# A change to a kernel

A Trainium2 kernel in raw Bass. Each change is traced through the code before it is run; then its result is given, and at the end why.

## The inputs

From the reference program:

~~~python
kernel_name = 'mk_prb_d1_jaxref_r8_f8fe02'
_drawn_inputs = setup_inputs
def setup_inputs(seed: int=0):
    np.random.seed(seed)
    _w = jnp.asarray
    def _L0_attn_setup():
        import jax, jax.numpy as jnp
        import numpy as np
        B, N, D = (2, 1024, 128)
        H = 16
        HD = D // H
        EPS = 1e-06
        def _feature_map(a):
            return jax.nn.elu(a) + 1.0
        key = jax.random.key(seed)
        ks = jax.random.split(key, 5)
        scale = 1.0 / np.sqrt(D)
        return {'x': jax.random.normal(ks[0], (B, N, D), dtype=jnp.float32), 'Wq': jax.random.normal(ks[1], (D, D), dtype=jnp.float32) * scale, 'Wk': jax.random.normal(ks[2], (D, D), dtype=jnp.float32) * scale, 'Wv': jax.random.normal(ks[3], (D, D), dtype=jnp.float32) * scale, 'Wo': jax.random.normal(ks[4], (D, D), dtype=jnp.float32) * scale}
    _L0_attn_in = _L0_attn_setup()
    def _L0_ffn_setup():
        import jax, jax.numpy as jnp
        import numpy as np
        E, D, F = (8, 128, 512)
        B, S = (4, 256)
        def _layernorm(x, g, b, eps=1e-05):
            mu = jnp.mean(x, axis=-1, keepdims=True)
            var = jnp.var(x, axis=-1, keepdims=True)
            return (x - mu) * jax.lax.rsqrt(var + eps) * g + b
        key = jax.random.key(seed)
        ks = jax.random.split(key, 5)
        return {'input_features': jax.random.normal(ks[0], (B, S, D), jnp.float32), 'centroids': jax.random.normal(ks[1], (E, D), jnp.float32) * 0.1, 'ln_g': jnp.ones((E, D), jnp.float32), 'ln_b': jnp.zeros((E, D), jnp.float32), 'w1': jax.random.normal(ks[2], (E, F, D), jnp.float32) * (1.0 / np.sqrt(D).astype(np.float32)), 'b1': jnp.zeros((E, F), jnp.float32), 'w2': jax.random.normal(ks[3], (E, D, F), jnp.float32) * (1.0 / np.sqrt(F).astype(np.float32)), 'b2': jnp.zeros((E, D), jnp.float32)}
    _L0_ffn_in = _L0_ffn_setup()
    _d = {'L0_attn_x': _L0_attn_in['x'], 'L0_attn_Wq': _L0_attn_in['Wq'], 'L0_attn_Wk': _L0_attn_in['Wk'], 'L0_attn_Wv': _L0_attn_in['Wv'], 'L0_attn_Wo': _L0_attn_in['Wo'], 'L0_ffn_centroids': _L0_ffn_in['centroids'], 'L0_ffn_ln_g': _L0_ffn_in['ln_g'], 'L0_ffn_ln_b': _L0_ffn_in['ln_b'], 'L0_ffn_w1': _L0_ffn_in['w1'], 'L0_ffn_b1': _L0_ffn_in['b1'], 'L0_ffn_w2': _L0_ffn_in['w2'], 'L0_ffn_b2': _L0_ffn_in['b2']}
    _x0 = _d['L0_attn_x']
    _d['L0_attn_x'] = jax.random.normal(jax.random.fold_in(jax.random.key(seed), 1), (16, 256, 128), dtype=_x0.dtype)
    del _x0
    return _d
def setup_inputs(seed=0):
    import zlib
    import numpy as np
    out = dict(_drawn_inputs(seed))
    spreads = {'L0_ffn_ln_g': (1.0, 0.2),
     'L0_ffn_ln_b': (0.0, 0.276),
     'L0_ffn_b1': (0.0, 0.284),
     'L0_ffn_b2': (0.0, 0.1)}
    factors = {'L0_attn_Wq': 7.135, 'L0_attn_Wk': 3.773}
    for name, (base, spread) in spreads.items():
        noise = np.random.default_rng([zlib.crc32(name.encode()), seed]).standard_normal(out[name].shape)
        drawn = base * np.exp(spread * noise) if base else spread * noise
        out[name] = jnp.asarray(drawn.astype(out[name].dtype))
    for name, factor in factors.items():
        out[name] = (out[name] * factor).astype(out[name].dtype)
    return out
~~~

## The kernel

This version passes the check below. Parts that the changes do not touch are left out, as marked.

~~~python
import concourse.bass as bass
from concourse import mybir
from contextlib import ExitStack
def linear_attention_and_routed_experts(
    nc, x_dram, wq_dram, wk_dram, wv_dram, wo_dram, cent_dram, g_dram, b_dram, w1_dram, b1_dram, w2_dram, b2_dram, out_dram,
):
    f32, bf16, f16, i32 = mybir.dt.float32, mybir.dt.bfloat16, mybir.dt.float16, mybir.dt.int32
    ALU = mybir.AluOpType
    ACT = mybir.ActivationFunctionType
    AX = mybir.AxisListType
    P = 128
    NB, NS, D = x_dram.shape
    NTOK = NB * NS
    NT = NTOK // P
    TB = NS // P
    _, FC, E = b1_dram.shape
    F = FC * P
    H = 16
    HD = D // H
    KVW = D + H
    NSTEP = NT + E - 1
    ZW = D + 4
    AT_C, AT_ALPHA = D, D + 1
    EPS_LN, EPS_ATT = 1e-5, 1e-6
    CHUNK = (0, 8, 20, 32)
    NCH = len(CHUNK) - 1
    TC = 12
    X_FIRST = 4
    TG = 4
    XN_ACT = (3, 2, 1)
    CHOOSE = (0, 16, 28, 32)
    STORES = 4
    NG = NT // TG
    LAG = 1
    V_BANKS = 3
    K_BANKS = 4
    TOKENS_AT = 10
    KV_PER_BANK = 3
    AHEAD = 4
    W1_RING = 8
    PARTS = 4
    TH = NT // PARTS
    PER_WORD = 3
    TURN = 3
    LOOK = 3
    ZT_RING = 3
    FFN_AT = NB
    G_TWO = (2, 5, 8, 11, 14)
    S_TWO = (3, 6)
    LATE = 3
    LATE_AT = 14
    PIECES = 8
    TP = NT // PIECES
    TO_TILES = 1.5 * P * 2.0 ** 23
    WORDS = NSTEP // PER_WORD
    assert D == P and TB == 2 and NSTEP == WORDS * PER_WORD and 8 * NT <= 256 and E == 8
    x_t = x_dram.rearrange("b (p j) d -> p b j d", p=P)
    out_t = out_dram.rearrange("b (p j) d -> p b j d", p=P)
    z_dram = nc.dram_tensor("z_rows", (NTOK, ZW), f32, kind="Internal").ap()
    z_t = z_dram.rearrange("(b p j) d -> p b j d", p=P, j=TB)
    out_rows = out_dram.rearrange("b n d -> (b n) d")
    ctx = ExitStack()
    with ctx:
        def sb(name, shape, dt=f32):
            return ctx.enter_context(nc.sbuf_tensor(name, shape, dt))
        def sem(name):
            return ctx.enter_context(nc.semaphore(name))
        bank = [ctx.enter_context(nc.psum_tensor(f"bank{i}", [P, 512], f32)) for i in range(8)]
        RANKS, TOKENS, KV = 7, 7, (5, 6, 4, 5, 6, 4)
        ZT, HT = 0, 5
        wq, wk, wo = (sb(n, [P, D]) for n in ("wq", "wk", "wo"))
        cent_wv = sb("cent_wv", [P, E + D])
        ln_g, ln_b = sb("ln_g", [P, E]), sb("ln_b", [P, E])
# ... lines 74 to 78 left out
        before = sb("before", [P, P], bf16)
# ... lines 80 to 82 left out
        tile_start = sb("tile_start", [P, NT, NT], f16)
        start_row = sb("start_row", [P, NT], bf16)
        token_no = sb("token_no", [P, NT])
        token_half = sb("token_half", [P, NT], f16)
        rank_e = sb("rank_e", [P, E, NT])
        ones_f = sb("ones_f", [P, E * NT])
        reach = sb("reach", [P, NSTEP, E - 1])
        step_8 = sb("step_8", [1, NSTEP])
        step_pos = sb("step_pos", [P, NSTEP])
        place_in_word = sb("place_in_word", [1, PER_WORD])
        x = sb("x", [P, NT, D])
        xn = sb("xn", [P, NT, ZW])
        rows = sb("rows", [P, NT, ZW])
        xnT = sb("xnT", [P, NT * P])
        stats = sb("stats", [P, NT, 6])
        ms_a, ms_b = sb("ms_a", [P, 3, TC]), sb("ms_b", [P, 2, TC])
        mean = sb("mean", [P, NT])
        var_e = sb("var_e", [P, 2, NT])
        std = sb("std", [P, 2, NT])
        nw_a, nw_b = sb("nw_a", [P, 2, TC]), sb("nw_b", [P, 2, TC])
        rinv = sb("rinv", [P, 2, TC])
        rstd = sb("rstd", [P, 2, NT])
        shift = sb("shift", [P, NT])
        spread = sb("spread", [P, NT])
        warm = sb("warm", [P, 1])
# ... lines 108 to 119 left out
        tile_val = sb("tile_val", [P, NT, NT], f16)
        token_at = sb("token_at", [P, NT], i32)
        starts = sb("starts", [P, E - 1])
        past = sb("past", [P, NSTEP, E - 1])
        ex_f, row_pos, row_ex, own = (sb(n, [P, NSTEP]) for n in ("ex_f", "row_pos", "row_ex", "own"))
        code = sb("code", [1, NSTEP])
        code_p = sb("code_p", [1, NSTEP])
        word_f, word = sb("word_f", [1, WORDS]), sb("word", [1, WORDS], i32)
        v_all = sb("v_all", [P, NT, E + KVW])
        feat_k = sb("feat_k", [P, NT, D])
        w1_now = feat_k
        kv_all = sb("kv_all", [P, NB, KVW])
        k_neg, k_exp = sb("k_neg", [P, 2, TB * P]), sb("k_exp", [P, K_BANKS, TB * P])
        q_neg, q_exp = k_neg, k_exp
        feat_q = sb("feat_q", [P, 2, TB * P])
        den, rden = sb("den", [P, TB, H]), sb("rden", [P, TB, H])
        heads = sb("heads", [P, 2, TB, D])
        headsT = sb("headsT", [P, 2, TB * P])
        base_late = sb("base_late", [P, LATE, D])
        scaled = sb("scaled", [P, TURN, D])
        rowsT = xn
        zT = sb("zT", [P, ZT_RING, P])
        hT = sb("hT", [P, 2, F])
        weight = sb("weight", [P, 2, 1])
        y_own = sb("y_own", [P, 2, D])
        x_first_in = sem("x_first_in")
        x_in = [sem(f"x_in{c}") for c in range(NCH)]
        cent_wv_in, small_in, bias_in, attw_in, w2_in = (sem(n) for n in ("cent_wv_in", "small_in", "bias_in", "attw_in", "w2_in"))
        w1_in = [sem(f"w1_in{i}") for i in range(W1_RING)]
        z_out = sem("z_out")
        gather_in = [sem(f"gather_in{i}") for i in range(AHEAD)]
        base_in = [sem(f"base_in{i}") for i in range(LATE)]
        late_ready = sem("late_ready")
        base_out = sem("base_out")
        y_out = sem("y_out")
        const_step, const_ready, ident_ready = sem("const_step"), sem("const_ready"), sem("ident_ready")
        aug_ready, rows_ready, lane_full, starts_full = (
            sem(n) for n in ("aug_ready", "rows_ready", "lane_full", "starts_full"))
        stat_done, chain, var_ready, std_ready = sem("stat_done"), sem("chain"), sem("var_ready"), sem("std_ready")
        xn_by_dve, xn_by_act, rstd_ready = sem("xn_by_dve"), sem("xn_by_act"), sem("rstd_ready")
        xt_done, xnT_ready = sem("xt_done"), sem("xnT_ready")
        route, max_ready, sig_exp, chosen_ready, meta_ready = (
            sem(n) for n in ("route", "max_ready", "sig_exp", "chosen_ready", "meta_ready"))
        ranks_done, tok_done, index_ready, expert_ready = (sem(n) for n in ("ranks_done", "tok_done", "index_ready", "expert_ready"))
        lane_ready, tile_val_ready, own_ready = sem("lane_ready"), sem("tile_val_ready"), sem("own_ready")
        v_done, v_copied = sem("v_done"), sem("v_copied")
        k_done, k_neg_ready, k_exp_ready, k_summed, kv_done, kv_ready = (
            sem(n) for n in ("k_done", "k_neg_ready", "k_exp_ready", "k_summed", "kv_done", "kv_ready"))
        q_done, q_neg_ready, q_exp_ready, q_ready = (sem(n) for n in ("q_done", "q_neg_ready", "q_exp_ready", "q_ready"))
        num_done, den_ready, rden_ready, heads_ready = (sem(n) for n in ("num_done", "den_ready", "rden_ready", "heads_ready"))
        ht_done, ht_copied, att_done, base_ready = (sem(n) for n in ("ht_done", "ht_copied", "att_done", "base_ready"))
        scaled_ready = sem("scaled_ready")
        turn_done, rowsT_ready, zt_ready, h_done, h_ready, y_done, y_own_ready, weight_ready, y_ready = (
            sem(n) for n in ("turn_done", "rowsT_ready", "zt_ready", "h_done", "h_ready", "y_done", "y_own_ready", "weight_ready", "y_ready"))
        block = ctx.enter_context(nc.Block(no_gpsimd_drain=True))
        def chunk_of(t):
            return [t < end for end in CHUNK[1:]].index(True)
        def wait_for(eng, s, n):
            if n > 0:
                eng.wait_ge(s, n)
        def hidden_bank(s):
            return 3 - s % 2
        def y_bank(s):
            return 7 - s % 2
        def q_bank(b):
            return bank[1 if b % 2 else 3]
        def num_bank(b):
            return bank[4 if b % 2 else 7]
        def out_bank(b):
            return bank[{NB - 3: 1, NB - 2: 4, NB - 1: 1}.get(b, 2 if b % 2 else 6)]
        def w1_place(s):
            return w1_now[:, s % W1_RING * FC:(s % W1_RING + 1) * FC, :]
        def one(v, i):
            return v[:, bass.ds(i, 1), 0:D].rearrange("p a d -> p (a d)")
        class Steps:
            def __init__(self, eng):
                self.eng, self.loaded = eng, {}
            def word(self, s):
                w = s // PER_WORD
                if w not in self.loaded:
                    self.loaded[w] = self.eng.value_load(word[0:1, w:w + 1], min_val=0, max_val=256 ** PER_WORD - 1)
                return self.loaded[w], 8 * (s % PER_WORD)
            def expert(self, s):
                v, at = self.word(s)
                return (v >> at) & 7 if at else v & 7
            def tile(self, s):
                v, at = self.word(s)
                return (v >> (at + 3)) & 31
        @block.sync
        def _(sp):
            def load_x(first_t, last_t):
                pairs = slice(first_t // TB, last_t // TB)
                return sp.dma_start(x[:, first_t:last_t, :].rearrange("p (b j) d -> p b j d", j=TB), x_t[:, pairs, :, :])
            load_x(0, X_FIRST).then_inc(x_first_in, 16)
            for c in range(NCH):
                load_x(X_FIRST if c == 0 else CHUNK[c], CHUNK[c + 1]).then_inc(x_in[c], 16)
            sp.dma_start(cent_wv[:, 0:E], cent_dram).then_inc(cent_wv_in, 16)
            sp.dma_start(cent_wv[:, E:E + D], wv_dram).then_inc(cent_wv_in, 16)
            for dst, src in ((wk, wk_dram), (wq, wq_dram), (wo, wo_dram)):
                sp.dma_start(dst[:, :], src).then_inc(attw_in, 16)
            for dst, src in ((ln_g, g_dram), (ln_b, b_dram)):
                sp.dma_start(dst[:, :], src).then_inc(small_in, 16)
            sp.dma_start(b1[:, :, :], b1_dram).then_inc(bias_in, 16)
            sp.dma_start(b2[:, :], b2_dram.rearrange("e d -> (e d)").partition_broadcast(P)).then_inc(bias_in, 16)
            sp.dma_start(w2[:, :], w2_dram).then_inc(w2_in, 16)
            sp.wait_ge(aug_ready, 2)
            sp.wait_ge(meta_ready, 2)
            sp.wait_ge(xn_by_act, NG)
            sp.wait_ge(xn_by_dve, NG)
            for c in range(STORES):
                pairs = slice(c * NB // STORES, (c + 1) * NB // STORES)
                part = slice(c * NT // STORES, (c + 1) * NT // STORES)
                sp.dma_start(z_t[:, pairs, :, :], xn[:, part, :].rearrange("p (b j) d -> p b j d", j=TB)).then_inc(z_out, 16)
            def fetch_w1(s):
                e = steps.expert(s)
                wait_for(sp, h_done, s - W1_RING + 1)
                sp.dma_start(w1_place(s).rearrange("p c d -> p (c d)"), w1_dram[:, bass.ds(e * F, F)]).then_inc(w1_in[s % W1_RING], 16)
            def store_base(c):
                part = slice(c * TP, (c + 1) * TP)
                sp.wait_ge(base_ready, (c + 1) * TP // TB)
                sp.dma_start(out_t[:, c * TP // TB:(c + 1) * TP // TB, :, :],
                             x[:, part, :].rearrange("p (b j) d -> p b j d", j=TB)).then_inc(base_out, 16)
            sp.wait_ge(expert_ready, 1)
            sp.wait_ge(kv_done, NB)
            steps = Steps(sp)
            for s in range(W1_RING):
                fetch_w1(s)
            for c in range(PIECES):
                store_base(c)
            for s in range(W1_RING, NSTEP):
                fetch_w1(s)
            sp.wait_ge(base_out, 16 * PIECES)
            sp.wait_ge(y_out, 16 * NT)
        @block.gpsimd
        def _(pool):
# ... lines 255 to 260 left out
            g.memset(before[:, :], 1.0).then_inc(const_step, 1)
            pool.wait_ge(const_step, 3)
            g.affine_select(out=ident[:, :], in_=ident[:, :], compare_op=ALU.not_equal, fill=1.0, base=0,
                            pattern=[[-1, P]], channel_multiplier=1).then_inc(ident_ready, 1)
            for col, shape in ((head_mask[:, 0:D], [0, HD]), (head_mask[:, D:KVW], [0, 1])):
                pat = [[-HD, H], shape]
                v = col.rearrange("p (h j) -> p h j", h=H)
                g.affine_select(out=v, in_=v, compare_op=ALU.is_ge, fill=0.0, base=0,
                                pattern=pat, channel_multiplier=1).then_inc(const_step, 1)
            pool.wait_ge(const_step, 5)
            for col, shape in ((head_mask[:, 0:D], [0, HD]), (head_mask[:, D:KVW], [0, 1])):
                v = col.rearrange("p (h j) -> p h j", h=H)
# ... lines 273 to 278 left out
            g.memset(ones_f[:, :], 1.0).then_inc(const_ready, 1)
            g.memset(upto[:, 0:1], 0.0).then_inc(const_ready, 1)
            g.iota(token_no[:, :], pattern=[[NS, NB], [1, TB]], base=-(NTOK // 2), channel_multiplier=TB, **fine).then_inc(const_ready, 1)
            g.iota(reach[:, :, :], pattern=[[P, NSTEP], [-P, E - 1]], base=0, channel_multiplier=0, **fine).then_inc(const_ready, 1)
            g.iota(step_8[:, :], pattern=[[8, NSTEP]], base=0, channel_multiplier=0, **fine).then_inc(const_ready, 1)
            g.iota(step_pos[:, :], pattern=[[P, NSTEP]], base=0, channel_multiplier=1, **fine).then_inc(const_ready, 1)
            for j in range(PER_WORD):
                g.memset(place_in_word[:, j:j + 1], float(256 ** j)).then_inc(const_ready, 1)
            g.memset(v_all[:, :, E + D:E + KVW], 1.0).then_inc(aug_ready, 1)
            g.memset(xn[:, :, AT_ALPHA + 1:ZW], 0.0).then_inc(aug_ready, 1)
            def gather(t):
                wait_for(pool, gather_in[t % AHEAD], 16 * (t // AHEAD))
                g.indirect_dma_start(
                    out=rows[:, t, :], out_offset=None, in_=z_dram,
                    in_offset=bass.IndirectOffsetOnAxis(ap=token_at[:, t:t + 1], axis=0),
                ).then_inc(gather_in[t % AHEAD], 16)
            def gather_base(i):
                g.indirect_dma_start(
                    out=base_late[:, i, :], out_offset=None, in_=out_rows,
                    in_offset=bass.IndirectOffsetOnAxis(ap=token_at[:, NT - LATE + i:NT - LATE + i + 1], axis=0),
                ).then_inc(base_in[i], 16)
            def scatter_added(t):
                pool.wait_ge(y_ready, min(t + E, NSTEP))
                g.indirect_dma_start(
                    out=out_rows, out_offset=bass.IndirectOffsetOnAxis(ap=token_at[:, t:t + 1], axis=0),
                    in_=rows[:, t, 0:D], in_offset=None, compute_op=ALU.add,
                ).then_inc(y_out, 16)
            def scatter_whole(t):
                pool.wait_ge(y_ready, min(t + E, NSTEP))
                g.indirect_dma_start(
                    out=out_rows, out_offset=bass.IndirectOffsetOnAxis(ap=token_at[:, t:t + 1], axis=0),
                    in_=rows[:, t, 0:D], in_offset=None,
                ).then_inc(y_out, 16)
            for b in range(NB):
                pool.wait_ge(k_exp_ready, b + 1)
                two = feat_k[:, TB * b:TB * (b + 1), :].rearrange("p j d -> p (j d)")
                g.tensor_tensor(two, two, k_exp[:, b % K_BANKS, :], ALU.add).then_inc(k_summed, 1)
            pool.wait_ge(z_out, 16 * STORES)
            pool.wait_ge(index_ready, 1)
            gather(0)
            gathers = iter(range(1, NT))
            for b in range(NB):
                pool.wait_ge(q_done, b + 1)
                gather(next(gathers))
                if b in G_TWO:
                    pool.wait_ge(num_done, b)
                    gather(next(gathers))
            for s in range(E):
                pool.wait_ge(h_done, s + 1)
                gather(next(gathers))
                if s in S_TWO:
                    pool.wait_ge(turn_done, s + LOOK + 2)
                    gather(next(gathers))
            pool.wait_ge(base_out, 16 * PIECES)
            for t in range(NT - LATE):
                scatter_added(t)
                if 0 <= t - LATE_AT < LATE:
                    gather_base(t - LATE_AT)
            for t in range(NT - LATE, NT):
                scatter_whole(t)
        @block.scalar
        def _(act):
            a = nc.scalar
            def sqrt_of(c):
                part = slice(CHUNK[c], CHUNK[c + 1])
                act.wait_ge(var_ready, c + 1)
                a.activation(std[:, :, part], var_e[:, :, part], ACT.Sqrt).then_inc(std_ready, 1)
            def copy_xnT(gr):
                act.wait_ge(xt_done, gr + 1)
                a.activation(xnT[:, gr * TG * P:(gr + 1) * TG * P], bank[gr % 2][:, :], ACT.Copy).then_inc(xnT_ready, 1)
            def normalise(gr):
                act.wait_ge(rstd_ready, chunk_of(gr * TG) + 1)
                for t in range(gr * TG, gr * TG + XN_ACT[chunk_of(gr * TG)]):
                    last = a.activation(xn[:, t, 0:D], x[:, t, :], ACT.Identity, bias=shift[:, t:t + 1], scale=rstd[:, 0, t:t + 1])
                last.then_inc(xn_by_act, 1)
            def expand_lanes():
                act.wait_ge(rows_ready, 1)
                a.activation(lane_neg[:, :, :], lane_row[:, :].unsqueeze(2).to_broadcast([P, P, NT]), ACT.Copy).then_inc(lane_full, 1)
            def copy_v(b):
                act.wait_ge(v_done, b + 1)
                a.activation(v_all[:, TB * b:TB * (b + 1), 0:E + D],
                             bank[2 + b % V_BANKS][:, 0:TB * (E + D)].rearrange("p (j d) -> p j d", j=TB), ACT.Copy).then_inc(v_copied, 1)
            act.wait_ge(rows_ready, 1)
            a.activation(warm[:, :], lane_row[:, 0:1], ACT.Sqrt)
            expand_lanes()
# ... lines 364 to 373 left out
            for gr in range(2, NG + LAG):
# ... lines 375 to 381 left out
                for j in range(TG // TB):
                    copy_v((gr - LAG) * TG // TB + j)
            act.wait_ge(max_ready, len(CHOOSE) - 1)
            a.activation(alpha_e[:, :], aff_max[:, :], ACT.Exp, scale=-1.0).then_inc(sig_exp, 1)
            def exp_of_k(b):
                part, neg = b % K_BANKS, b % 2
                act.wait_ge(k_done, b + 1)
                wait_for(act, k_summed, b - K_BANKS + 1)
                a.activation(k_neg[:, neg, :], bank[part][:, 0:TB * P], ACT.Relu, scale=-1.0).then_inc(k_neg_ready, 1)
                a.activation(feat_k[:, TB * b:TB * (b + 1), :].rearrange("p j d -> p (j d)"), bank[part][:, 0:TB * P], ACT.Relu)
                act.wait_ge(k_neg_ready, b + 1)
                a.activation(k_exp[:, part, :], k_neg[:, neg, :], ACT.Exp, scale=-1.0).then_inc(k_exp_ready, 1)
            for b in range(NB):
                exp_of_k(b)
            def exp_of_q(b, par):
                act.wait_ge(q_done, b + 1)
                wait_for(act, q_ready, b - 1)
                a.activation(q_neg[:, par, :], q_bank(b)[:, 0:TB * P], ACT.Relu, scale=-1.0).then_inc(q_neg_ready, 1)
                act.wait_ge(q_neg_ready, b + 1)
                a.activation(q_exp[:, par, :], q_neg[:, par, :], ACT.Exp, scale=-1.0).then_inc(q_exp_ready, 1)
            def copy_headsT(b, par):
                act.wait_ge(ht_done, b + 1)
                a.activation(headsT[:, par, :], bank[HT][:, 0:TB * P], ACT.Copy).then_inc(ht_copied, 1)
            def hidden(s, par, e):
                act.wait_ge(h_done, s + 1)
                for c in range(FC):
                    last = a.activation(hT[:, par, c * P:(c + 1) * P], bank[hidden_bank(s)][:, c * P:(c + 1) * P], ACT.Relu,
                                        bias=b1[:, c, bass.ds(e, 1)])
                last.then_inc(h_ready, 1)
            def copy_rowsT(t):
                act.wait_ge(turn_done, t + 1)
                a.activation(rowsT[:, t, 0:D], bank[ZT][:, 0:P], ACT.Copy).then_inc(rowsT_ready, 1)
            act.wait_ge(k_summed, NB - 2)
            act.wait_ge(bias_in, 16 * 2)
            act.wait_ge(expert_ready, 1)
            steps = Steps(act)
            steps.word(0)
            for j in range(FFN_AT + NSTEP):
                s = j - FFN_AT
                if j < NB:
                    exp_of_q(j, j % 2)
                if 0 <= s + LOOK < NT:
                    copy_rowsT(s + LOOK)
                if s >= 0:
                    hidden(s, s % 2, steps.expert(s))
# ... lines 427 to 431 left out
        def _(pe):
            t_ = nc.tensor
            pe.wait_ge(ident_ready, 1)
            def transpose_x(gr):
                pe.wait_ge(xn_by_dve, gr + 1)
                pe.wait_ge(xn_by_act, gr + 1)
                wait_for(pe, xnT_ready, gr - 1)
                for j in range(TG):
                    last = t_.transpose(bank[gr % 2][:, j * P:(j + 1) * P], xn[:, gr * TG + j, 0:D], ident[:, :])
                last.then_inc(xt_done, 1)
            def values(b):
                pe.wait_ge(xnT_ready, TB * b // TG + 1)
                wait_for(pe, v_copied, b - V_BANKS + 1)
                for j in range(TB):
                    t = TB * b + j
                    last = t_.matmul(bank[2 + b % V_BANKS][:, j * (E + D):(j + 1) * (E + D)], xnT[:, t * P:(t + 1) * P], cent_wv[:, :],
                                     start=True, stop=True)
                last.then_inc(v_done, 1)
# ... lines 450 to 458 left out
            def ranks():
                pe.wait_ge(const_ready, 6)
                pe.wait_ge(chosen_ready, 1)
                hot = chosen[:, :, :].rearrange("p e t -> p (e t)")
                t_.matmul(bank[RANKS][:, 0:E * NT], before[:, :], hot, start=True, stop=True)
                t_.matmul(bank[RANKS][:, E * NT:2 * E * NT], ones[:, :], hot, start=True, stop=True).then_inc(ranks_done, 1)
            def tokens():
                pe.wait_ge(tile_val_ready, 1)
                for t in range(NT):
                    if t % TH == 0:
                        pe.wait_ge(lane_ready, t // TH + 1)
                    last = t_.matmul(bank[TOKENS][:, 0:NT], lane_hot[:, :, t], tile_val[:, :, t],
                                     start=(t == 0), stop=(t == NT - 1))
                last.then_inc(tok_done, 1)
            def project_k(b):
                pe.wait_ge(xnT_ready, NG)
                wait_for(pe, k_exp_ready, b - K_BANKS + 1)
                if 2 <= b < K_BANKS:
                    pe.wait_ge(v_copied, NB)
                for j in range(TB):
                    t = TB * b + j
                    last = t_.matmul(bank[b % K_BANKS][:, j * P:(j + 1) * P], xnT[:, t * P:(t + 1) * P], wk[:, :], start=True, stop=True)
                last.then_inc(k_done, 1)
            def keys_values(b):
                pe.wait_ge(k_summed, b + 1)
                wait_for(pe, kv_ready, (b // KV_PER_BANK - len(KV) // 2 + 1) * KV_PER_BANK)
                at = b % KV_PER_BANK * KVW
                for j in range(TB):
                    last = t_.matmul(bank[KV[b // KV_PER_BANK]][:, at:at + KVW], feat_k[:, TB * b + j, :], v_all[:, TB * b + j, E:E + KVW],
                                     start=(j == 0), stop=(j == TB - 1))
                last.then_inc(kv_done, 1)
            def project_q(b):
                wait_for(pe, q_ready, b - 1)
                t_.matmul(q_bank(b)[:, 0:TB * P], wq[:, :], xnT[:, b * (TB * P):(b + 1) * (TB * P)], start=True, stop=True)\
                  .then_inc(q_done, 1)
            def num(b, par):
                pe.wait_ge(q_ready, b + 1)
                pe.wait_ge(kv_ready, NB)
                if b == 0:
                    pe.wait_ge(index_ready, 1)
                wait_for(pe, heads_ready, b - 1)
                for j in range(TB):
                    mm = t_.matmul(num_bank(b)[:, j * KVW:(j + 1) * KVW], feat_q[:, par, j * P:(j + 1) * P], kv_all[:, b, :],
                                   start=True, stop=True)
                mm.then_inc(num_done, 1)
            def turn_heads(b, par):
                pe.wait_ge(heads_ready, b + 1)
                wait_for(pe, ht_copied, b)
                for j in range(TB):
                    mm = t_.transpose(bank[HT][:, j * P:(j + 1) * P], heads[:, par, j, :], ident[:, :])
                mm.then_inc(ht_done, 1)
            def out_project(b, par):
                pe.wait_ge(ht_copied, b + 1)
                wait_for(pe, base_ready, b - 1)
                if b == NB - 2:
                    pe.wait_ge(heads_ready, NB)
                for j in range(TB):
                    mm = t_.matmul(out_bank(b)[:, j * D:(j + 1) * D], headsT[:, par, j * P:(j + 1) * P], wo[:, :],
                                   start=True, stop=True)
                mm.then_inc(att_done, 1)
            def turn_rows(t):
                pe.wait_ge(scaled_ready, t + 1)
                wait_for(pe, rowsT_ready, t)
                t_.transpose(bank[ZT][:, 0:P], scaled[:, t % TURN, :], ident[:, :]).then_inc(turn_done, 1)
            def hidden(s, par):
                pe.wait_ge(zt_ready, s + 1)
                pe.wait_ge(w1_in[s % W1_RING], 16 * (s // W1_RING + 1))
                if s == 1:
                    pe.wait_ge(base_ready, NB - 4)
                for c in range(FC):
                    last = t_.matmul(bank[hidden_bank(s)][:, c * P:(c + 1) * P], w1_now[:, s % W1_RING * FC + c, :], zT[:, s % ZT_RING, :],
                                     start=True, stop=True)
                last.then_inc(h_done, 1)
            def second(s, par, e):
                pe.wait_ge(h_ready, s + 1)
                wait_for(pe, y_own_ready, s - 1)
                if s == 0:
                    pe.wait_ge(heads_ready, NB - 1)
                if s == 1:
                    pe.wait_ge(base_ready, NB - 3)
                for c in range(FC):
                    last = t_.matmul(bank[y_bank(s)][:, 0:D], hT[:, par, c * P:(c + 1) * P],
                                     w2[:, bass.ds(e * (FC * D) + c * D, D)], start=(c == 0), stop=(c == FC - 1))
                last.then_inc(y_done, 1)
# ... lines 543 to 577 left out
        def _(dve):
            v_ = nc.vector
            def statistics(c):
                if c < NCH:
                    dve.wait_ge(x_in[c] if c else x_first_in, 16)
                    for t in range(CHUNK[c], CHUNK[c + 1]):
                        if t == X_FIRST:
                            dve.wait_ge(x_in[c], 16)
                        ins = v_.bn_stats(stats[:, t, :], x[:, t, :])
                        if t == CHUNK[c + 1] - 1:
                            ins.then_inc(stat_done, 1)
                        yield
            chained = [0]
            def step(ins, filling):
                chained[0] += 1
                ins.then_inc(chain, 1)
                next(filling, None)
                dve.wait_ge(chain, chained[0])
            def moments(c, filling):
# ... lines 597 to 607 left out
                v_.tensor_scalar(var_e[:, 0, part], var, 1.0, EPS_LN, ALU.mult, ALU.add)
                v_.tensor_scalar(var_e[:, 1, part], var, 1.0 + EPS_LN, EPS_LN * EPS_LN, ALU.mult, ALU.add).then_inc(var_ready, 1)
            def rsqrts(c, filling):
                part = slice(CHUNK[c], CHUNK[c + 1])
                n = CHUNK[c + 1] - CHUNK[c]
                dve.wait_ge(std_ready, c + 1)
                dve.wait_ge(var_ready, c + 1)
                step(v_.reciprocal(rinv[:, :, 0:n], std[:, :, part]), filling)
                step(v_.tensor_tensor(nw_a[:, :, 0:n], rinv[:, :, 0:n], rinv[:, :, 0:n], ALU.mult), filling)
                step(v_.tensor_tensor(nw_b[:, :, 0:n], nw_a[:, :, 0:n], var_e[:, :, part], ALU.mult), filling)
                step(v_.tensor_scalar(nw_a[:, :, 0:n], nw_b[:, :, 0:n], -0.5, 1.5, ALU.mult, ALU.add), filling)
                step(v_.tensor_tensor(rstd[:, :, part], rinv[:, :, 0:n], nw_a[:, :, 0:n], ALU.mult), filling)
                v_.scalar_tensor_tensor(shift[:, part], mean[:, part], -1.0, rstd[:, 0, part], ALU.mult, ALU.mult).then_inc(rstd_ready, 1)
            def normalise(c):
                for t in range(CHUNK[c], CHUNK[c + 1]):
                    if t % TG >= XN_ACT[c]:
                        ins = v_.tensor_scalar(xn[:, t, 0:D], x[:, t, :], mean[:, t:t + 1], rstd[:, 0, t:t + 1], ALU.subtract, ALU.mult)
                        if t % TG == TG - 1:
                            ins.then_inc(xn_by_dve, 1)
                        yield
            def finish(work):
                for _ in work:
                    pass
# ... lines 631 to 646 left out
            def second_norm():
                v_.tensor_tensor(spread[:, :], var_e[:, 0, :], rstd[:, 0, :], ALU.mult).then_inc(chain, 1)
                dve.wait_ge(chain, chained[0] + 1)
                v_.tensor_tensor(xn[:, :, AT_C], spread[:, :], rstd[:, 1, :], ALU.mult).then_inc(meta_ready, 1)
            steps_done = [0]
            def then(ins):
                steps_done[0] += 1
                ins.then_inc(route, 1)
                dve.wait_ge(route, steps_done[0])
            ahead = upto[:, 0:E * NT].rearrange("p (e t) -> p e t", e=E)
            rank_p = bank[RANKS][:, 0:E * NT].rearrange("p (e t) -> p e t", e=E)
            def choose(c):
# ... lines 659 to 661 left out
                dve.wait_ge(v_copied, CHOOSE[c + 1] // TB)
                v_.tensor_reduce(aff_max[:, part], aff, AX.X, ALU.max).then_inc(max_ready, 1)
                dve.wait_ge(max_ready, c + 1)
                if c == 0:
# ... lines 666 to 673 left out
            def weights():
                dve.wait_ge(sig_exp, 1)
                then(v_.tensor_scalar(alpha_1[:, :], alpha_e[:, :], 1.0, None, ALU.add))
                v_.reciprocal(xn[:, :, AT_ALPHA:AT_ALPHA + 1], alpha_1[:, :].unsqueeze(2)).then_inc(meta_ready, 1)
            def positions():
                dve.wait_ge(ranks_done, 1)
                total_p = bank[RANKS][:, E * NT:2 * E * NT]
                then(v_.tensor_tensor_scan(upto[:, 1:], ones_f[:, :], total_p, 0.0, ALU.mult, ALU.add))
                then(v_.tensor_tensor(rt_b[:, :, :], ahead, rank_p, ALU.add))
                then(v_.tensor_tensor(rt_a[:, :, :], rt_b[:, :, :], chosen[:, :, :], ALU.mult))
                then(v_.tensor_reduce(pos[:, :], rt_a[:, :, :].rearrange("p e t -> p t e"), AX.X, ALU.add))
                then(v_.tensor_scalar(pos_up[:, :], pos[:, :], -(P - 1) / 2.0, TO_TILES, ALU.add, ALU.add))
                v_.tensor_scalar(hi[:, :], pos_up[:, :], -TO_TILES, None, ALU.add)
                then(v_.scalar_tensor_tensor(lo_neg[:, :], pos_up[:, :], -TO_TILES, pos[:, :], ALU.add, ALU.subtract))
            def hot_tiles():
                dve.wait_ge(starts_full, 2)
                then(v_.tensor_tensor(tile_hot[:, :, :], tile_start[:, :, :], hi[:, :].unsqueeze(1).to_broadcast([P, NT, NT]), ALU.is_equal))
                v_.tensor_tensor(tile_val[:, :, :], tile_hot[:, :, :], token_half[:, :].unsqueeze(1).to_broadcast([P, NT, NT]), ALU.mult)\
                  .then_inc(tile_val_ready, 1)
            def hot_lanes(h):
                dve.wait_ge(lane_full, 1)
                part = slice(h * TH, (h + 1) * TH)
                v_.tensor_tensor(lane_hot[:, :, part], lane_neg[:, :, part], lo_neg[:, part].unsqueeze(1).to_broadcast([P, P, TH]),
                                 ALU.is_equal).then_inc(lane_ready, 1)
            def slot_tokens():
                dve.wait_ge(tok_done, 1)
                v_.tensor_scalar(token_at[:, :], bank[TOKENS][:, 0:NT], float(NTOK // 2), None, ALU.add).then_inc(index_ready, 1)
            def staircase():
                dve.wait_ge(const_ready, 14)
                then(v_.tensor_scalar(starts[:, :], upto[:, NT:(E - 1) * NT + 1:NT], float(NTOK - 1), None, ALU.min))
                then(v_.tensor_tensor(past[:, :, :], reach[:, :, :], starts[:, :].unsqueeze(1).to_broadcast([P, NSTEP, E - 1]), ALU.is_gt))
                v_.tensor_reduce(ex_f[:, :], past[:, :, :], AX.X, ALU.add).then_inc(own_ready, 1)
            def words():
                dve.wait_ge(own_ready, 1)
                then(v_.scalar_tensor_tensor(code[:, :], ex_f[0:1, :], -7.0, step_8[:, :], ALU.mult, ALU.add))
                then(v_.tensor_tensor(code_p[:, :].rearrange("p (w j) -> p w j", j=PER_WORD),
                                      code[:, :].rearrange("p (w j) -> p w j", j=PER_WORD),
                                      place_in_word[:, :].unsqueeze(1).to_broadcast([1, WORDS, PER_WORD]), ALU.mult))
                then(v_.tensor_reduce(word_f[:, :], code_p[:, :].rearrange("p (w j) -> p w j", j=PER_WORD), AX.X, ALU.add))
                v_.tensor_copy(word[:, :], word_f[:, :]).then_inc(expert_ready, 1)
            def owners():
                then(v_.scalar_tensor_tensor(row_pos[:, :], ex_f[:, :], -float(P), step_pos[:, :], ALU.mult, ALU.add))
                then(v_.tensor_tensor(past[:, :, :], row_pos[:, :].unsqueeze(2).to_broadcast([P, NSTEP, E - 1]),
                                      upto[:, NT:(E - 1) * NT + 1:NT].unsqueeze(1).to_broadcast([P, NSTEP, E - 1]), ALU.is_ge))
                then(v_.tensor_reduce(row_ex[:, :], past[:, :, :], AX.X, ALU.add))
                v_.tensor_tensor(own[:, :], row_ex[:, :], ex_f[:, :], ALU.is_equal).then_inc(own_ready, 1)
            for c in range(len(CHOOSE) - 2):
# ... lines 721 to 728 left out
            def mask_kv(g):
                some = slice(g * KV_PER_BANK, min((g + 1) * KV_PER_BANK, NB))
                n = some.stop - some.start
                dve.wait_ge(kv_done, some.stop)
                v_.tensor_tensor(kv_all[:, some, :], bank[KV[g]][:, 0:n * KVW].rearrange("p (b c) -> p b c", c=KVW),
                                 head_mask[:, :].unsqueeze(1).to_broadcast([P, n, KVW]), ALU.mult).then_inc(kv_ready, n)
# ... lines 735 to 748 left out
            def scale(t):
                dve.wait_ge(gather_in[t % AHEAD], 16 * (t // AHEAD + 1))
                wait_for(dve, turn_done, t - TURN + 1)
                v_.tensor_scalar(scaled[:, t % TURN, :], rows[:, t, 0:D], rows[:, t, AT_C:AT_C + 1], None, ALU.mult).then_inc(scaled_ready, 1)
            def features_q(b, par):
                dve.wait_ge(q_exp_ready, b + 1)
                wait_for(dve, num_done, b - 1)
                v_.scalar_tensor_tensor(feat_q[:, par, :], q_bank(b)[:, 0:TB * P], 0.0, q_exp[:, par, :], ALU.max, ALU.add)\
                  .then_inc(q_ready, 1)
            def divide(b, par, between):
                dve.wait_ge(num_done, b + 1)
                nd = num_bank(b)[:, 0:TB * KVW].rearrange("p (j c) -> p j c", j=TB)
                v_.tensor_scalar(den[:, :, :], nd[:, :, D:KVW], EPS_ATT, None, ALU.add).then_inc(den_ready, 1)
                between()
                dve.wait_ge(den_ready, b + 1)
                v_.reciprocal(rden[:, :, :], den[:, :, :]).then_inc(rden_ready, 1)
                wait_for(dve, ht_done, b - 1)
                dve.wait_ge(rden_ready, b + 1)
                v_.tensor_tensor(heads[:, par, :, :].rearrange("p j (h m) -> p j h m", h=H),
                                 nd[:, :, 0:D].rearrange("p j (h m) -> p j h m", h=H),
                                 rden[:, :, :].unsqueeze(3).to_broadcast([P, TB, H, HD]), ALU.mult).then_inc(heads_ready, 1)
            def add_attention(b):
                dve.wait_ge(att_done, b + 1)
                two = x[:, b * TB:(b + 1) * TB, :]
                v_.tensor_tensor(two, out_bank(b)[:, 0:TB * D].rearrange("p (j d) -> p j d", j=TB), two, ALU.add).then_inc(base_ready, 1)
            def turned(s, e, tile):
                dve.wait_ge(rowsT_ready, min(s + 1, NT))
                wait_for(dve, h_done, s - ZT_RING + 1)
                v_.tensor_scalar(zT[:, s % ZT_RING, :], one(rowsT, tile), ln_g[:, bass.ds(e, 1)], ln_b[:, bass.ds(e, 1)],
                                 ALU.mult, ALU.add).then_inc(zt_ready, 1)
            def result(s, par, e, tile):
                dve.wait_ge(y_done, s + 1)
                v_.tensor_tensor(weight[:, par, :], own[:, s:s + 1], rows[:, bass.ds(tile, 1), AT_ALPHA:AT_ALPHA + 1].rearrange("p a d -> p (a d)"),
                                 ALU.mult).then_inc(weight_ready, 1)
                v_.tensor_tensor(y_own[:, par, :], bank[y_bank(s)][:, 0:D], b2[:, bass.ds(e * D, D)], ALU.add).then_inc(y_own_ready, 1)
            def accumulate(s, par, tile):
                dve.wait_ge(weight_ready, s + 1)
                dve.wait_ge(y_own_ready, s + 1)
                wait_for(dve, y_ready, s)
                if s >= NT - LATE:
                    dve.wait_ge(late_ready, LATE)
                v_.scalar_tensor_tensor(one(rows, tile), y_own[:, par, :], weight[:, par, :], one(rows, tile), ALU.mult, ALU.add)\
                  .then_inc(y_ready, 1)
            def nothing_between():
                pass
            def attention(j):
                q = (lambda: features_q(j, j % 2)) if j < NB else nothing_between
                if 0 <= j - 1 < NB:
                    divide(j - 1, (j - 1) % 2, q)
                else:
                    q()
            def add_base(i):
                t = NT - LATE + i
                dve.wait_ge(base_in[i], 16)
                v_.tensor_tensor(rows[:, t, 0:D], rows[:, t, 0:D], base_late[:, i, :], ALU.add).then_inc(late_ready, 1)
            dve.wait_ge(small_in, 16 * 2)
            dve.wait_ge(bias_in, 16 * 2)
            dve.wait_ge(own_ready, 2)
            steps = Steps(dve)
            steps.word(0)
            for j in range(FFN_AT + NSTEP + 2):
                s = j - FFN_AT
                if s >= 2:
                    result(s - 2, s % 2, steps.expert(s - 2), steps.tile(s - 2))
                if -2 <= s < 0:
                    turned(s + 2, steps.expert(s + 2), steps.tile(s + 2))
                attention(j)
                if s >= 2:
                    accumulate(s - 2, s % 2, steps.tile(s - 2))
                if 2 <= s + 2 < NSTEP:
                    turned(s + 2, steps.expert(s + 2), steps.tile(s + 2))
                if 0 <= s + LOOK + 2 < NT:
                    scale(s + LOOK + 2)
                if 0 <= j - 3 < NB:
                    add_attention(j - 3)
                if s == NT - LATE:
                    for i in range(LATE):
                        add_base(i)
                if 0 <= s + 3 < NSTEP:
                    steps.word(s + 3)
def kernel(L0_attn_x, L0_attn_Wq, L0_attn_Wk, L0_attn_Wv, L0_attn_Wo, L0_ffn_centroids, L0_ffn_ln_g, L0_ffn_ln_b,
           L0_ffn_w1, L0_ffn_b1, L0_ffn_w2, L0_ffn_b2):
    import numpy as np
    import concourse.bacc as bacc
    from concourse.bass_utils import run_bass_kernel_spmd
    P = 128
    x = np.ascontiguousarray(L0_attn_x)
    w1, b1, w2 = (np.asarray(v) for v in (L0_ffn_w1, L0_ffn_b1, L0_ffn_w2))
    E, F, D = w1.shape
    C = F // P
    laid = {
        "x": x,
        "wqT": np.asarray(L0_attn_Wq).T, "wkT": np.asarray(L0_attn_Wk).T,
        "wvT": np.asarray(L0_attn_Wv).T, "woT": np.asarray(L0_attn_Wo).T,
        "centT": np.asarray(L0_ffn_centroids).T, "gT": np.asarray(L0_ffn_ln_g).T, "bT": np.asarray(L0_ffn_ln_b).T,
        "w1T": w1.transpose(2, 0, 1).reshape(D, E * F),
        "b1T": b1.reshape(E, C, P).transpose(2, 1, 0),
        "w2T": w2.reshape(E, D, C, P).transpose(3, 0, 2, 1).reshape(P, E * C * D),
        "b2": np.asarray(L0_ffn_b2),
    }
    nc = bacc.Bacc("TRN2", target_bir_lowering=False, num_devices=1)
    arrays, args = {}, []
    for name, a in laid.items():
        a = np.ascontiguousarray(a)
        arrays["in_" + name] = a
        args.append(nc.dram_tensor("in_" + name, a.shape, mybir.dt.from_np(a.dtype), kind="ExternalInput").ap())
    args.append(nc.dram_tensor("out", x.shape, mybir.dt.from_np(x.dtype), kind="ExternalOutput").ap())
    linear_attention_and_routed_experts(nc, *args)
    r = run_bass_kernel_spmd(nc, [arrays], core_ids=[0])
    return r.results[0]["out"]
~~~

## The check

Each version is built for the chip and then run in the instruction-level simulator with its race detector on. The run must end, and the outputs must be finite and agree with the reference within bounds. A version can fail by a data race, a semaphore race, a deadlock, NaN or inf, wrong values, a read of memory that it has not written, or a refusal by the build. The simulator fills memory that was never written with NaN and refuses most reads of bytes that still belong to an earlier tile.

## Change 1, to the kernel above

~~~diff
--- before.py
+++ after.py
@@ -20,6 +20,7 @@
     KVW = D + H
     NSTEP = NT + E - 1
     ZW = D + 4
+    ZB = ZW + D
     AT_C, AT_ALPHA = D, D + 1
     EPS_LN, EPS_ATT = 1e-5, 1e-6
     CHUNK = (0, 8, 20, 32)
@@ -45,10 +46,8 @@
     LOOK = 3
     ZT_RING = 3
     FFN_AT = NB
-    G_TWO = (2, 5, 8, 11, 14)
-    S_TWO = (3, 6)
-    LATE = 3
-    LATE_AT = 14
+    EARLY = NB + 1
+    G_STEPS = E
     PIECES = 8
     TP = NT // PIECES
     TO_TILES = 1.5 * P * 2.0 ** 23
@@ -56,7 +55,7 @@
     assert D == P and TB == 2 and NSTEP == WORDS * PER_WORD and 8 * NT <= 256 and E == 8
     x_t = x_dram.rearrange("b (p j) d -> p b j d", p=P)
     out_t = out_dram.rearrange("b (p j) d -> p b j d", p=P)
-    z_dram = nc.dram_tensor("z_rows", (NTOK, ZW), f32, kind="Internal").ap()
+    z_dram = nc.dram_tensor("z_rows", (NTOK, ZB), f32, kind="Internal").ap()
     z_t = z_dram.rearrange("(b p j) d -> p b j d", p=P, j=TB)
     out_rows = out_dram.rearrange("b n d -> (b n) d")
     ctx = ExitStack()
@@ -92,7 +91,7 @@
         place_in_word = sb("place_in_word", [1, PER_WORD])
         x = sb("x", [P, NT, D])
         xn = sb("xn", [P, NT, ZW])
-        rows = sb("rows", [P, NT, ZW])
+        rows = sb("rows", [P, NT, ZB])
         xnT = sb("xnT", [P, NT * P])
         stats = sb("stats", [P, NT, 6])
         ms_a, ms_b = sb("ms_a", [P, 3, TC]), sb("ms_b", [P, 2, TC])
@@ -135,7 +134,6 @@
         den, rden = sb("den", [P, TB, H]), sb("rden", [P, TB, H])
         heads = sb("heads", [P, 2, TB, D])
         headsT = sb("headsT", [P, 2, TB * P])
-        base_late = sb("base_late", [P, LATE, D])
         scaled = sb("scaled", [P, TURN, D])
         rowsT = xn
         zT = sb("zT", [P, ZT_RING, P])
@@ -148,9 +146,8 @@
         w1_in = [sem(f"w1_in{i}") for i in range(W1_RING)]
         z_out = sem("z_out")
         gather_in = [sem(f"gather_in{i}") for i in range(AHEAD)]
-        base_in = [sem(f"base_in{i}") for i in range(LATE)]
         late_ready = sem("late_ready")
-        base_out = sem("base_out")
+        base_out, z_base_out = sem("base_out"), sem("z_base_out")
         y_out = sem("y_out")
         const_step, const_ready, ident_ready = sem("const_step"), sem("const_ready"), sem("ident_ready")
         aug_ready, rows_ready, lane_full, starts_full = (
@@ -228,8 +225,9 @@
             sp.wait_ge(xn_by_dve, NG)
             for c in range(STORES):
                 pairs = slice(c * NB // STORES, (c + 1) * NB // STORES)
-                part = slice(c * NT // STORES, (c + 1) * NT // STORES)
-                sp.dma_start(z_t[:, pairs, :, :], xn[:, part, :].rearrange("p (b j) d -> p b j d", j=TB)).then_inc(z_out, 16)
+                for j in range(TB):
+                    part = slice(c * NT // STORES + j, (c + 1) * NT // STORES, TB)
+                    sp.dma_start(z_t[:, pairs, j, 0:ZW], xn[:, part, :]).then_inc(z_out, 16)
             def fetch_w1(s):
                 e = steps.expert(s)
                 wait_for(sp, h_done, s - W1_RING + 1)
@@ -239,6 +237,9 @@
                 sp.wait_ge(base_ready, (c + 1) * TP // TB)
                 sp.dma_start(out_t[:, c * TP // TB:(c + 1) * TP // TB, :, :],
                              x[:, part, :].rearrange("p (b j) d -> p b j d", j=TB)).then_inc(base_out, 16)
+                for j in range(TB):
+                    sp.dma_start(z_t[:, c * TP // TB:(c + 1) * TP // TB, j, ZW:ZB],
+                                 x[:, c * TP + j:(c + 1) * TP:TB, :]).then_inc(z_base_out, 16)
             sp.wait_ge(expert_ready, 1)
             sp.wait_ge(kv_done, NB)
             steps = Steps(sp)
@@ -288,15 +289,11 @@
             g.memset(xn[:, :, AT_ALPHA + 1:ZW], 0.0).then_inc(aug_ready, 1)
             def gather(t):
                 wait_for(pool, gather_in[t % AHEAD], 16 * (t // AHEAD))
+                width = ZW if t < EARLY else ZB
                 g.indirect_dma_start(
-                    out=rows[:, t, :], out_offset=None, in_=z_dram,
+                    out=rows[:, t, 0:width], out_offset=None, in_=z_dram[:, 0:width],
                     in_offset=bass.IndirectOffsetOnAxis(ap=token_at[:, t:t + 1], axis=0),
                 ).then_inc(gather_in[t % AHEAD], 16)
-            def gather_base(i):
-                g.indirect_dma_start(
-                    out=base_late[:, i, :], out_offset=None, in_=out_rows,
-                    in_offset=bass.IndirectOffsetOnAxis(ap=token_at[:, NT - LATE + i:NT - LATE + i + 1], axis=0),
-                ).then_inc(base_in[i], 16)
             def scatter_added(t):
                 pool.wait_ge(y_ready, min(t + E, NSTEP))
                 g.indirect_dma_start(
@@ -313,29 +310,27 @@
                 pool.wait_ge(k_exp_ready, b + 1)
                 two = feat_k[:, TB * b:TB * (b + 1), :].rearrange("p j d -> p (j d)")
                 g.tensor_tensor(two, two, k_exp[:, b % K_BANKS, :], ALU.add).then_inc(k_summed, 1)
-            pool.wait_ge(z_out, 16 * STORES)
+            pool.wait_ge(z_out, 16 * STORES * TB)
             pool.wait_ge(index_ready, 1)
             gather(0)
             gathers = iter(range(1, NT))
             for b in range(NB):
                 pool.wait_ge(q_done, b + 1)
                 gather(next(gathers))
-                if b in G_TWO:
-                    pool.wait_ge(num_done, b)
-                    gather(next(gathers))
-            for s in range(E):
+            pool.wait_ge(z_base_out, 16 * PIECES * TB)
+            for s in range(G_STEPS):
                 pool.wait_ge(h_done, s + 1)
                 gather(next(gathers))
-                if s in S_TWO:
-                    pool.wait_ge(turn_done, s + LOOK + 2)
-                    gather(next(gathers))
             pool.wait_ge(base_out, 16 * PIECES)
-            for t in range(NT - LATE):
-                scatter_added(t)
-                if 0 <= t - LATE_AT < LATE:
-                    gather_base(t - LATE_AT)
-            for t in range(NT - LATE, NT):
-                scatter_whole(t)
+            for t in range(NT):
+                if t < EARLY:
+                    scatter_added(t)
+                else:
+                    scatter_whole(t)
+                for t in gathers:
+                    pool.wait_ge(h_done, t - EARLY + 1)
+                    gather(t)
+                    break
         @block.scalar
         def _(act):
             a = nc.scalar
@@ -785,8 +780,8 @@
                 dve.wait_ge(weight_ready, s + 1)
                 dve.wait_ge(y_own_ready, s + 1)
                 wait_for(dve, y_ready, s)
-                if s >= NT - LATE:
-                    dve.wait_ge(late_ready, LATE)
+                if s >= EARLY:
+                    dve.wait_ge(late_ready, min(s, NT - 1) - EARLY + 1)
                 v_.scalar_tensor_tensor(one(rows, tile), y_own[:, par, :], weight[:, par, :], one(rows, tile), ALU.mult, ALU.add)\
                   .then_inc(y_ready, 1)
             def nothing_between():
@@ -797,10 +792,8 @@
                     divide(j - 1, (j - 1) % 2, q)
                 else:
                     q()
-            def add_base(i):
-                t = NT - LATE + i
-                dve.wait_ge(base_in[i], 16)
-                v_.tensor_tensor(rows[:, t, 0:D], rows[:, t, 0:D], base_late[:, i, :], ALU.add).then_inc(late_ready, 1)
+            def add_base(t):
+                v_.tensor_tensor(rows[:, t, 0:D], rows[:, t, 0:D], rows[:, t, ZW:ZB], ALU.add).then_inc(late_ready, 1)
             dve.wait_ge(small_in, 16 * 2)
             dve.wait_ge(bias_in, 16 * 2)
             dve.wait_ge(own_ready, 2)
@@ -819,11 +812,10 @@
                     turned(s + 2, steps.expert(s + 2), steps.tile(s + 2))
                 if 0 <= s + LOOK + 2 < NT:
                     scale(s + LOOK + 2)
+                    if s + LOOK + 2 >= EARLY:
+                        add_base(s + LOOK + 2)
                 if 0 <= j - 3 < NB:
                     add_attention(j - 3)
-                if s == NT - LATE:
-                    for i in range(LATE):
-                        add_base(i)
                 if 0 <= s + 3 < NSTEP:
                     steps.word(s + 3)
 def kernel(L0_attn_x, L0_attn_Wq, L0_attn_Wk, L0_attn_Wv, L0_attn_Wo, L0_ffn_centroids, L0_ffn_ln_g, L0_ffn_ln_b,
~~~

### Trace

**Step 1, hunks.**
- `ZB = ZW + D` = 260. `EARLY` = 17 and `G_STEPS` = 8 replace `G_TWO`, `S_TWO`, `LATE`, `LATE_AT`.
- `z_dram` and `rows` get rows of 260 elements; `base_late` goes.
- Semaphores: `base_in` (3) go, `z_base_out` comes.
- SP: `z_out` stores split by j; `store_base` adds two DMAs into z columns 132:260.
- Pool: `gather` gets a width; `gather_base` goes; the `z_out` count, gather schedule and scatter loop change.
- DVE: `accumulate` has a new `late_ready` wait; `add_base(t)` reads `rows[:, t, ZW:ZB]` and follows `scale`.

**Step 2, space.** `rows` grows by 32*128*4 = 16384 B per partition and `base_late` returns 1536, net 14848. The printed tensors sum as follows. Constants up to `place_in_word`: 8168. `x` 16384, `xn` 16896, `rows` 33280, `xnT` 16384: 91112. Statistics through `warm`: 93564. `tile_val` through `word`: 97900. `v_all` 19456, `feat_k` 16384, `kv_all` 9216: 142956. `k_neg` through `y_own`: 163700. Some declarations are left out. Their uses imply `w2` 16384, `b2` 4096, `b1` 128, `ident` 512, `head_mask` 576, `upto` 1028, and `lane_neg` at 8192 if 16-bit, with `lane_hot` the same tensor. Tile and routing scratch adds about 6 KB. That gives about 200.6 KB against about 208 KiB, the usable size given by the Trainium skill's SBUF page. It fits by roughly 12 KB on inferred dtypes. `lane_hot` feeds a matmul with the f16 `tile_val`, which supports 16 bits. Some risk remains here.

**Step 3, z stores.** For c=0, j=1: `part` = slice(1, 8, 2), tiles 1,3,5,7; `pairs` = 0..3. Destination `z_t[:, 0:4, 1, 0:132]` is [128,4,132], and so is the source. For c=3, j=0: tiles 24,26,28,30 and pairs 12..15. Increments: 4*2 DMAs of 16 = 128, and Pool waits `16 * STORES * TB` = 128. Only the full total is waited for, so partial counts of overlapping DMAs cannot satisfy it.

**Step 4, base stores.** TP = 4. For c=0: pairs 0..1, tiles 0,2 and then 1,3. For c=7: pairs 14..15, tiles 28,30 and then 29,31. Each is [128,2,128]. `store_base` first waits `base_ready` >= 2(c+1), exactly the pairs that `add_attention` has written into x. No later instruction writes x. The total is 8*2*16 = 256, equal to Pool's wait. Row 256b + 2p + j in `z_dram` is the token order of `token_no`, so the base half lands beside its own token.

**Step 5, do early gathers touch base columns while they are being written?** Gathers 0..16 use `z_dram[:, 0:132]`; the stores write 132:260. The bytes are disjoint. Gathers 17..31 read all 260 columns, and `pool.wait_ge(z_base_out, 16 * PIECES * TB)` stands before gather 17. Both column groups are therefore written before these reads.

**Step 6, row stride of a narrowed indirect source.** The index must step 260 elements while the slice is 132 wide. The view's axis-0 step is 260. If the builder took the multiplier from the width instead, every early gather would be wrong. The Trainium skill does not say, and no printed line shows it. The expression names the intended rows, but this stays the main uncertainty.

**Step 7, gather count.** gather(0); the q loop takes 1..16; the h loop takes 17..24; seven remain, 25..31, one after each of scatters 0..6. The inner `for t in gathers` rebinds t only after the scatter has used it, and the outer range is unaffected. After 31 the iterator is empty. Before issuing, each gather waits for the previous one on its lane (gather 25 waits `gather_in[1]` >= 96), so increments on a lane never overlap.

**Step 8, a cycle between Pool and DVE?** `scale(t)` runs at s = t-5.
- `scale(16)` at s=11 needs gather 16, bound only to `q_done` 16.
- Gather 17 needs `base_ready` 16, produced by `add_attention(15)` at j=18, s=2. DVE first needs it at s=12. SP issues `store_base` before `fetch_w1(8)`; step 8 comes later than s=2, so nothing is held.
- Gather 24 needs `h_done` 8, DVE needs it at s=19.
- Gather 25 follows scatter 0 (`y_ready` 8, given by `accumulate(7)` at s=9) and `h_done` 9. DVE needs it at s=20.
- Gather 31 follows scatter 6 (`y_ready` 14, at s=15) and `h_done` 15. DVE needs it at s=26.

Every producer lies earlier than its consumer. The final scatter waits `y_ready` 39, and the 32 scatters together give `y_out` 512, SP's final wait.

**Step 9, late_ready.** `add_base(17)` is at s=12 and `add_base(31)` at s=26: 15 increments. `accumulate(17)` at s=19 waits 1; `accumulate(31)` at s=33 waits 15; `accumulate(38)` waits min(38,31)-16 = 15. The code word 8s - 7e encodes tile s-e with expert e, so step s touches at most tile s. For tile 20 the first possible step is 20, which waits 4 = `add_base(17..20)`. The read after write is closed by a semaphore.

**Step 10, add_base operands.** It reads columns 132:260 of tile t, filled by the gather whose `gather_in` count `scale(t)` has just awaited on DVE. Only t >= 17 is used, and those gathers are 260 wide. `scale` reads columns 0:128 before `add_base` overwrites them. The skill calls the VectorE queue strict FIFO, and its DRAIN paragraph says the next op does not start until the pipe empties; its warning concerns reads after writes. This is a write after a read, and `scaled` keeps the unadded rows. Both inputs are SBUF tensors starting at partition 0, so the quadrant warning does not apply.

**Step 11, scatters.** Tiles 0..16 lack the base and use accumulate-add onto `out`, with `base_out` at 128 awaited. Tiles 17..31 contain it and are written whole. That split matches `EARLY` on all three sides. `y_ready` >= t+8 covers the last expert step of tile t. Indices are distinct tokens, so the scatters write different rows. Gathers interleaved with them no longer read `out`.

**Step 12, alias `rowsT = xn`.** ACT overwrites xn only after `turn_done`, which descends from `scale`, a gather and `z_out` 128. All eight store reads have finished.

**Step 13, weighing.** No fault was established. The riskiest new access is `add_base` reading `rows[:, t, ZW:ZB]`, closed by the `z_base_out` wait of 256 before gather 17 and the `gather_in` wait in `scale`. Residual doubts are the stride of the narrowed gather (wrong values) and SBUF space (refusal). The forecast is a pass.

Verdict before the run: it passes the check (chance of passing: 80 in 100).

### Result

The version was refused by the build.

~~~text
AssertionError: indirect_dma_start: the indexed AP [[260, 4096], [1, 132]] (in_ when in_offset is given, out when out_offset is given) must be contiguous. The chip reads each indexed row at base + index * (product of the sizes after the offset axis) and ignores the AP's strides. Index a contiguous view instead, for example flatten the tensor and multiply the indices by the real row stride.
  line 848, in kernel: linear_attention_and_routed_experts(nc, *args)
  line 254, in linear_attention_and_routed_experts: @block.gpsimd
  line 315, in _: gather(0)
  line 293, in gather: g.indirect_dma_start(
~~~

## Trying a fix

Step 6 held this as a doubt: `gather(0)` passes `z_dram[:, 0:width]`, the message's [[260, 4096], [1, 132]], so the chip would step 132, not 260. Early gathers need contiguous 132-wide rows, late ones 260-wide rows. Two tensors supply both; no other printed indexed view is narrowed.

~~~diff
--- before.py
+++ after.py
@@ -56,6 +56,8 @@
     x_t = x_dram.rearrange("b (p j) d -> p b j d", p=P)
     out_t = out_dram.rearrange("b (p j) d -> p b j d", p=P)
-    z_dram = nc.dram_tensor("z_rows", (NTOK, ZB), f32, kind="Internal").ap()
+    z_dram = nc.dram_tensor("z_rows", (NTOK, ZW), f32, kind="Internal").ap()
     z_t = z_dram.rearrange("(b p j) d -> p b j d", p=P, j=TB)
+    zb_dram = nc.dram_tensor("zb_rows", (NTOK, ZB), f32, kind="Internal").ap()
+    zb_t = zb_dram.rearrange("(b p j) d -> p b j d", p=P, j=TB)
     out_rows = out_dram.rearrange("b n d -> (b n) d")
     ctx = ExitStack()
@@ -226,7 +228,9 @@
             for c in range(STORES):
                 pairs = slice(c * NB // STORES, (c + 1) * NB // STORES)
+                part = slice(c * NT // STORES, (c + 1) * NT // STORES)
+                sp.dma_start(z_t[:, pairs, :, :], xn[:, part, :].rearrange("p (b j) d -> p b j d", j=TB)).then_inc(z_out, 16)
                 for j in range(TB):
                     part = slice(c * NT // STORES + j, (c + 1) * NT // STORES, TB)
-                    sp.dma_start(z_t[:, pairs, j, 0:ZW], xn[:, part, :]).then_inc(z_out, 16)
+                    sp.dma_start(zb_t[:, pairs, j, 0:ZW], xn[:, part, :]).then_inc(z_out, 16)
             def fetch_w1(s):
                 e = steps.expert(s)
@@ -239,5 +243,5 @@
                              x[:, part, :].rearrange("p (b j) d -> p b j d", j=TB)).then_inc(base_out, 16)
                 for j in range(TB):
-                    sp.dma_start(z_t[:, c * TP // TB:(c + 1) * TP // TB, j, ZW:ZB],
+                    sp.dma_start(zb_t[:, c * TP // TB:(c + 1) * TP // TB, j, ZW:ZB],
                                  x[:, c * TP + j:(c + 1) * TP:TB, :]).then_inc(z_base_out, 16)
             sp.wait_ge(expert_ready, 1)
@@ -292,5 +296,5 @@
                 width = ZW if t < EARLY else ZB
                 g.indirect_dma_start(
-                    out=rows[:, t, 0:width], out_offset=None, in_=z_dram[:, 0:width],
+                    out=rows[:, t, 0:width], out_offset=None, in_=z_dram if t < EARLY else zb_dram,
                     in_offset=bass.IndirectOffsetOnAxis(ap=token_at[:, t:t + 1], axis=0),
                 ).then_inc(gather_in[t % AHEAD], 16)
@@ -311,5 +315,5 @@
                 two = feat_k[:, TB * b:TB * (b + 1), :].rearrange("p j d -> p (j d)")
                 g.tensor_tensor(two, two, k_exp[:, b % K_BANKS, :], ALU.add).then_inc(k_summed, 1)
-            pool.wait_ge(z_out, 16 * STORES * TB)
+            pool.wait_ge(z_out, 16 * STORES * (TB + 1))
             pool.wait_ge(index_ready, 1)
             gather(0)
~~~

Both indexed sources are now whole tensors, so the row size equals the row step, 132 or 260. The added copies raise `z_out` to 4 * 3 * 16 = 192, which Pool awaits before `gather(0)`; `rowsT` therefore still overwrites `xn` only after all its readers. SBUF use is unchanged. The remaining risks are a detector objection to `add_base` overwriting what `scale` has just read, and faults hidden behind the refusal. A pass is likely. Chance of passing: 83 in 100.

The patched version passed the check.

The run confirms that whole tensors on the indexed side satisfy the build and that the counts, 192 for `z_out` included, pass; the patched version was not run on a chip. The patch cures the fault. It gives up a single table: normalised rows are stored twice, and `gather(0)` also waits for copies it does not read. That wait protects `xn` from `rowsT`; a separate semaphore awaited before `copy_rowsT` could do so instead.

## Why change 1 failed

The deciding rule comes from the message: the indexed side of `indirect_dma_start` must be contiguous, because a row's address is base + index * (product of the sizes after the offset axis) and the strides of the view are ignored. The builder asserts this while tracing the Pool block. Before the change, `z_dram` was `(NTOK, ZW)` and was indexed whole, so size and step agreed.

On a chip. The build refuses this version, so no program exists and nothing reaches a chip.

The trace in hindsight. Step 6 went wrong. It asked the right question and even wrote "The view's axis-0 step is 260", then left it at "The expression names the intended rows" and weighed the doubt as possible wrong values beside an 80% pass. Step 5 went wrong with it: by the message's rule index 1 would start at element 132, the first base column of row 0, so the bytes of the early gathers and of the base stores would not be disjoint. The printed code offered a warning: every indexed operand of the passing kernel, `z_dram` and `out_rows`, is a whole contiguous tensor.

Step 10 overstated its ground. It cited the DRAIN paragraph but not the sentence there that a next op that is not held starts earlier. The patched version leaves `scale` then `add_base` as it was and passes, so that pair was no fault for the checker.

The doubt of step 2 about space did not come true: the patched version has the same SBUF tensors. Steps 4, 7, 8 and 9 hold by recount. The total of step 3 held for the failing version; the patch raises it.

To carry over. When a change alters the view on the indexed side of an indirect DMA, compare the row step of the access pattern with the product of the sizes after the offset axis. If they differ, as with a column slice of a wider table, or if the view is not contiguous in another way, expect the build to refuse it.
